# A change to a kernel

A Trainium2 kernel in raw Bass for eight cores. Each change is traced through the code before it is run; then its result is given, and at the end why.

## The inputs

From the reference program:

~~~python
kernel_name = 'mk_seq_preln_d1_jaxref_2048_0aeabf'
def setup_inputs(seed: int = 0):
    np.random.seed(seed)
    _w = jnp.asarray
    def _L0_attn_setup():
        import jax, jax.numpy as jnp
        import numpy as np
        D_MODEL = 2048
        NUM_HEADS = 16
        HEAD_DIM = D_MODEL // NUM_HEADS
        key = jax.random.key(seed)
        ks = jax.random.split(key, 6)
        B, T = (4, 2048)
        x = jax.random.normal(ks[0], (B, T, D_MODEL), dtype=jnp.float32)
        s = 1.0 / np.sqrt(D_MODEL)
        Wq = jax.random.normal(ks[1], (D_MODEL, D_MODEL), dtype=jnp.float32) * s
        Wk = jax.random.normal(ks[2], (D_MODEL, D_MODEL), dtype=jnp.float32) * s
        Wv = jax.random.normal(ks[3], (D_MODEL, D_MODEL), dtype=jnp.float32) * s
        Wo = jax.random.normal(ks[4], (D_MODEL, D_MODEL), dtype=jnp.float32) * s
        bo = jax.random.normal(ks[5], (D_MODEL,), dtype=jnp.float32) * 0.01
        return {'x': x, 'Wq': Wq, 'Wk': Wk, 'Wv': Wv, 'Wo': Wo, 'bo': bo}
    _L0_attn_in = _L0_attn_setup()
    def _L0_ffn_setup():
        import jax, jax.numpy as jnp
        import numpy as np
        B, S, H, I, E, TOP_K, NS = (2, 2048, 2048, 1408, 8, 2, 2)
        SI = I * NS
        INIT = 0.02
        key = jax.random.key(seed)
        ks = jax.random.split(key, 9)
        f32 = jnp.float32
        return {'hidden_states': jax.random.normal(ks[0], (B, S, H), f32), 'router_w': jax.random.normal(ks[1], (E, H), f32) * INIT, 'gate_w': jax.random.normal(ks[2], (E, H, I), f32) * INIT, 'up_w': jax.random.normal(ks[3], (E, H, I), f32) * INIT, 'down_w': jax.random.normal(ks[4], (E, I, H), f32) * INIT, 's_gate_w': jax.random.normal(ks[5], (H, SI), f32) * INIT, 's_gate_b': jnp.zeros((SI,), f32), 's_up_w': jax.random.normal(ks[6], (H, SI), f32) * INIT, 's_up_b': jnp.zeros((SI,), f32), 's_down_w': jax.random.normal(ks[7], (SI, H), f32) * INIT, 's_down_b': jnp.zeros((H,), f32)}
    _L0_ffn_in = _L0_ffn_setup()
    _d = {
        "L0_attn_x": _L0_attn_in["x"],
        "L0_attn_Wq": _L0_attn_in["Wq"],
        "L0_attn_Wk": _L0_attn_in["Wk"],
        "L0_attn_Wv": _L0_attn_in["Wv"],
        "L0_attn_Wo": _L0_attn_in["Wo"],
        "L0_attn_bo": _L0_attn_in["bo"],
        "L0_ffn_router_w": _L0_ffn_in["router_w"],
        "L0_ffn_gate_w": _L0_ffn_in["gate_w"],
        "L0_ffn_up_w": _L0_ffn_in["up_w"],
        "L0_ffn_down_w": _L0_ffn_in["down_w"],
        "L0_ffn_s_gate_w": _L0_ffn_in["s_gate_w"],
        "L0_ffn_s_gate_b": _L0_ffn_in["s_gate_b"],
        "L0_ffn_s_up_w": _L0_ffn_in["s_up_w"],
        "L0_ffn_s_up_b": _L0_ffn_in["s_up_b"],
        "L0_ffn_s_down_w": _L0_ffn_in["s_down_w"],
        "L0_ffn_s_down_b": _L0_ffn_in["s_down_b"],
    }
    _x0 = _d["L0_attn_x"]
    _d["L0_attn_x"] = jax.random.normal(jax.random.fold_in(jax.random.key(seed), 1), (2, 8192, 2048), dtype=_x0.dtype)
    del _x0
    return _d
~~~

## The kernel

This version passes the check below. Parts that the changes do not touch are left out, as marked.

~~~python
import numpy as np
from contextlib import ExitStack
import concourse.bass as bass
import concourse.mybir as mybir
from concourse.bass_utils import run_bass_kernel_spmd
F32 = mybir.dt.float32
BF16 = mybir.dt.bfloat16
AF = mybir.ActivationFunctionType
ALU = mybir.AluOpType
AX = mybir.AxisListType.X
B, T, D = 2, 8192, 2048
NE, II, SI = 8, 1408, 2816
NI = II // 128
NSI = SI // 128
ND = D // 128
EPS = 1e-5
ISC = float(1.0 / np.sqrt(128.0))
TCORE = 2048
TH = 1024
NG = 16
NX, NL, NS = 8, 5, 12
NU = (NE + 2) * NI
NDN = (NE + 2) * 16
NWD = NE + 2
def up_index(hf, e, i):
    return hf * NU + e * NI + i
def down_index(hf, e, ut, k):
    return hf * NDN + e * 16 + ut * 2 + k
def build():
    nc = bass.Bass("TRN2", target_bir_lowering=False)
    def din(name, shape):
        return nc.dram_tensor(name, shape, F32, kind="ExternalInput").ap()
# ... lines 33 to 51 left out
    out = nc.dram_tensor("out", [TCORE, D], F32, kind="ExternalOutput").ap()
    qT_d = nc.dram_tensor("qT_d", [512, T], BF16, kind="Internal").ap()
    kT_d = nc.dram_tensor("kT_d", [512, T], BF16, kind="Internal").ap()
    v_d = nc.dram_tensor("v_d", [4, 128, T], BF16, kind="Internal").ap()
    scr1_d = nc.dram_tensor("scr1_d", [128, ND * TH], BF16, kind="Internal").ap()
    top = ExitStack()
    def sem(name):
        return top.enter_context(nc.semaphore("s_" + name))
    def sems(name, n):
        return [sem(f"{name}{i}") for i in range(n)]
    s_const, s_rw, s_wqkv, s_ones = sem("const"), sem("rw"), sem("wqkv"), sem("ones")
    s_xin = sems("xin", NX)
    s_nm, s_sd, s_ln = sem("nm"), sem("sd"), sem("ln")
    s_tr, s_lnT, s_mm, s_qkv = sem("tr"), sem("lnT"), sem("mm"), sem("qkv")
    s_st = sems("st", NS)
    s_qld, s_kld, s_vld = sem("qld"), sem("kld"), sem("vld")
    s_sc, s_ex, s_pv, s_lnd, s_rec = sem("sc"), sem("ex"), sem("pv"), sem("lnd"), sem("rec")
    s_ctx, s_ctr, s_scr, s_spill = sem("ctx"), sem("ctr"), sem("scr"), sem("spill")
    s_wo = sems("wo", ND)
    s_bo, s_rl = sem("bo"), sem("rl")
    s_res = sems("res", 8)
    s_op, s_oadd = sem("op"), sem("oadd")
    s_nm2, s_sd2, s_ln2 = sem("nm2"), sem("sd2"), sem("ln2")
    s_tr2, s_ln2T, s_lg, s_lgc, s_sel = sem("tr2"), sem("ln2T"), sem("lg"), sem("lgc"), sem("sel")
    s_e1, s_comb, s_ptr, s_cmbT = sem("e1"), sem("comb"), sem("ptr"), sem("cmbT")
    s_crow, s_cbm, s_cb = sem("crow"), sem("cbm"), sem("cb")
    s_gld, s_uld = sems("gld", 2), sems("uld", 2)
    s_dld = sems("dld", NI)
    s_gmm, s_umm, s_act, s_t2 = sem("gmm"), sem("umm"), sem("act"), sem("t2")
    s_dmm, s_dadd, s_sdb = sem("dmm"), sem("dadd"), sem("sdb")
    s_out = sem("out")
    s_vf, s_af = sem("vf"), sem("af")
    def sb(es, name, shape, dt=F32):
        return es.enter_context(nc.sbuf_tensor(name, shape, dt))
    def ps(es, name, shape, dt=F32):
        return es.enter_context(nc.psum_tensor(name, shape, dt))
    identb = sb(top, "identb", [128, 128], BF16)
    identf_sb = sb(top, "identf_sb", [128, 128])
    onesb = sb(top, "onesb", [128, 128], BF16)
    onesf_sb = sb(top, "onesf_sb", [1, 128])
    sgb_sb = sb(top, "sgb_sb", [128, NSI])
    sub_sb = sb(top, "sub_sb", [128, NSI])
    rwT = sb(top, "rwT", [128, ND * NE], BF16)
    eps_c = sb(top, "eps_c", [128, 1])
    with ExitStack() as es:
        wq_sb = sb(es, "wq_sb", [128, 4 * D], BF16)
        wk_sb = sb(es, "wk_sb", [128, 4 * D], BF16)
        wv_sb = sb(es, "wv_sb", [128, 4 * D], BF16)
        xa = [sb(es, f"xa{i}", [128, D]) for i in range(NX)]
        junk = sb(es, "junk", [128, D])
        lntm = [sb(es, f"lntm{i}", [128, D], BF16) for i in range(NL)]
# ... lines 103 to 105 left out
        st_nm = sb(es, "st_nm", [128, 8])
        st_sq = sb(es, "st_sq", [128, 8])
        st_sd = sb(es, "st_sd", [128, 8])
        st_rs = sb(es, "st_rs", [128, 8])
        p1tr = [ps(es, f"p1tr{i}", [128, 1024], BF16) for i in range(4)]
        p1mm = [ps(es, f"p1mm{i}", [128, 512]) for i in range(2)]
    s1h = [sb(top, f"s1h{i}", [128, D]) for i in range(8)]
    combT = sb(top, "combT", [128, TH])
    with ExitStack() as es:
        scrT = [sb(es, f"scrT{i}", [128, ND * TH], BF16) for i in range(2)]
        with ExitStack() as e2:
            qT = sb(e2, "qT", [128, T], BF16)
            kT = sb(e2, "kT", [128, T], BF16)
            v_tm = sb(e2, "v_tm", [128, T], BF16)
            wT = [sb(e2, f"wT{i}", [128, 1024], BF16) for i in range(2)]
            ctx_sb = [sb(e2, f"ctx{i}", [128, 1024], BF16) for i in range(2)]
            lnD = sb(e2, "lnD", [128, 1024])
            recip = sb(e2, "recip", [128, 1024])
            psS = [ps(e2, f"psS{i}", [128, 1024]) for i in range(2)]
            ps_sums = ps(e2, "ps_sums", [128, 1024])
            ps_ctx = ps(e2, "ps_ctx", [128, 1024])
    vtA = [psS[0][:, 0:64].bitcast(BF16), psS[0][:, 512:576].bitcast(BF16)]
    with ExitStack() as es:
        scr = sb(es, "scr", [128, ND * TH], BF16)
        wo_sb = [sb(es, f"wo{i}", [128, D], BF16) for i in range(ND)]
        bo_sb = sb(es, "bo_sb", [1, D])
        psP = [ps(es, f"psP{i}", [128, D]) for i in range(2)]
    with ExitStack() as es:
        ln2T = sb(es, "ln2T", [128, ND * TH], BF16)
        silu_sb = sb(es, "silu_sb", [128, TH])
        with ExitStack() as e4:
            ln2tm = [sb(e4, f"ln2tm{i}", [128, D], BF16) for i in range(8)]
            junk2 = sb(e4, "junk2", [128, D])
# ... lines 139 to 145 left out
            comb = [sb(e4, f"comb{i}", [128, 8]) for i in range(2)]
            p4tr = [ps(e4, f"p4tr{i}", [128, 1024], BF16) for i in range(4)]
            ps_lg = [ps(e4, f"ps_lg{i}", [128, 512]) for i in range(2)]
            ps_pt = ps(e4, "ps_pt", [128, 512])
        A = sb(es, "A_sb", [128, NI * TH], BF16)
        u7 = sb(es, "u7", [128, TH])
        wd_sb = sb(es, "wd_sb", [128, NI * D], BF16)
        row = sb(es, "row", [1, D])
        cb_sb = sb(es, "cb_sb", [128, TH])
        gw_r = [sb(es, f"gw{i}", [128, D], BF16) for i in range(2)]
        uw_r = [sb(es, f"uw{i}", [128, D], BF16) for i in range(2)]
        psG = [ps(es, f"psG{i}", [128, TH]) for i in range(2)]
        psU = [ps(es, f"psU{i}", [128, TH]) for i in range(2)]
    def out_rows(hf, ut):
        base = 1024 * hf + 512 * (ut // 4) + (ut % 4)
        return slice(base, base + 509, 4)
    def sync_program(sy):
        def load_x(g):
            for k in range(4):
                tt = 4 * g + k
                if tt >= NX:
                    sy.wait_ge(s_ln, tt - NX + 1)
                sy.dma_start(out=xa[tt % NX][:], in_=x[128 * tt:128 * (tt + 1), :]).then_inc(s_xin[tt % NX], 16)
        def store_qkv(g):
            for j in range(12):
                sy.wait_ge(s_qkv, 12 * g + j + 1)
                if j < 8:
                    dst = (qT_d, kT_d)[j // 4]
                    sy.dma_start(out=dst[128 * (j % 4):128 * (j % 4 + 1), 512 * g:512 * (g + 1)],
                                 in_=stage[j][:]).then_inc(s_st[j], 16)
                else:
                    tt = 4 * g + j - 8
                    for hl in range(4):
                        sy.dma_start(out=v_d[hl][:, 128 * tt:128 * (tt + 1)],
                                     in_=stage[j][:, 128 * hl:128 * (hl + 1)]).then_inc(s_st[j], 16)
        load_x(0)
        load_x(1)
        for g in range(NG):
            if g + 2 < NG:
                load_x(g + 2)
            store_qkv(g)
        for j in range(NS):
            sy.wait_ge(s_st[j], (16 if j < 8 else 64) * NG)
        for h in range(4):
            if h > 0:
                sy.wait_ge(s_sc, 512 * h)
            sy.dma_start(out=qT[:], in_=qT_d[128 * h:128 * (h + 1), :]).then_inc(s_qld, 16)
            sy.dma_start(out=kT[:], in_=kT_d[128 * h:128 * (h + 1), :]).then_inc(s_kld, 16)
            if h > 0:
                sy.wait_ge(s_pv, 512 * h)
            sy.dma_start(out=v_tm[:], in_=v_d[h]).then_inc(s_vld, 16)
        sy.wait_ge(s_scr, 256)
        sy.dma_start(out=scr1_d, in_=scrT[1][:]).then_inc(s_spill, 16)
        for hf in range(2):
            if hf == 1:
                sy.wait_ge(s_dadd, NDN)
                sy.wait_ge(s_dmm, NDN)
                sy.dma_start(out=scr[:], in_=scr1_d).then_inc(s_rl, 16)
            sy.dma_start(out=bo_sb[:], in_=bo_row).then_inc(s_bo, 16)
            if hf == 1:
                sy.wait_ge(s_out, 128)
            for ut in range(8):
                sy.dma_start(out=s1h[ut][:], in_=xres[out_rows(hf, ut), :]).then_inc(s_res[ut], 16)
            for e in range(NE):
                if e == 0:
                    sy.wait_ge(s_cmbT, 8 * (hf + 1))
                else:
                    sy.wait_ge(s_cbm, 8 * hf + e)
                sy.dma_start(out=row[0:1, 0:TH], in_=combT[e:e + 1, :]).then_inc(s_crow, 16)
            sy.wait_ge(s_cbm, 8 * (hf + 1))
            sy.dma_start(out=row[:], in_=sdb).then_inc(s_sdb, 16)
        sy.wait_ge(s_out, 256)
    def pool_program(g):
        for dst, src in ((identb, identf), (identf_sb, identf), (onesf_sb, onesf),
                         (sgb_sb, sgb_t), (sub_sb, sub_t)):
            g.dma_start(out=dst[:], in_=src).then_inc(s_const, 16)
        for w_sb, w_in in ((wq_sb, wq), (wk_sb, wk)):
            for oc in range(4):
                g.dma_start(out=w_sb[:, oc * D:(oc + 1) * D].rearrange("p (d c) -> p d c", c=128),
                            in_=w_in[oc]).then_inc(s_wqkv, 16)
        g.dma_start(out=wv_sb[:].rearrange("p (d c) -> p d c", c=512), in_=wv).then_inc(s_wqkv, 16)
        g.dma_start(out=rwT[:], in_=rwt).then_inc(s_rw, 16)
        def load_up(u, src_g, src_u):
            if u >= 2:
                g.wait_ge(s_umm, u - 1)
            g.dma_start(out=gw_r[u % 2][:].rearrange("p (d c) -> p d c", c=128),
                        in_=src_g).then_inc(s_gld[u % 2], 16)
            g.dma_start(out=uw_r[u % 2][:].rearrange("p (d c) -> p d c", c=128),
                        in_=src_u).then_inc(s_uld[u % 2], 16)
        for hf in range(2):
            if hf == 0:
                g.wait_ge(s_scr, 256)
                g.wait_ge(s_spill, 16)
            else:
                g.wait_ge(s_dadd, NDN)
                g.wait_ge(s_dmm, NDN)
            for d in range(ND):
                g.dma_start(out=wo_sb[d][:], in_=wo[d]).then_inc(s_wo[d], 16)
            for e in range(NE):
                for i in range(NI):
                    if i == 0 and e == 0:
                        g.wait_ge(s_cmbT, 8 * (hf + 1))
                    load_up(up_index(hf, e, i), gw[e, i], uw[e, i])
                    if i == 0 and e > 0:
                        g.wait_ge(s_dmm, down_index(hf, e, 0, 0))
                    g.dma_start(out=wd_sb[:, i * D:(i + 1) * D], in_=dw[e, i]).then_inc(s_dld[i], 16)
# ... lines 252 to 257 left out
    def tensor_program(t):
        t.wait_ge(s_const, 80)
        def transposes(g):
            for d in range(ND):
                n = 16 * g + d
                if n >= 4:
                    t.wait_ge(s_lnT, n - 3)
                for k in range(4):
                    tt = 4 * g + k
                    if d == 0:
                        t.wait_ge(s_ln, tt + 1)
                    ins = t.transpose(p1tr[d % 4][:, 128 * k:128 * (k + 1)],
                                      lntm[tt % NL][:, 128 * d:128 * (d + 1)], identb[:])
                ins.then_inc(s_tr, 1)
        def project(g):
            for j in range(12):
                n = 12 * g + j
                if n >= 2:
                    t.wait_ge(s_qkv, n - 1)
                for d in range(ND):
                    if j == 0:
                        t.wait_ge(s_lnT, 16 * g + d + 1)
                    act = lnT[g % 2][:, 512 * d:512 * (d + 1)]
                    if j < 8:
                        w_sb = (wq_sb, wk_sb)[j // 4]
                        lhs = w_sb[:, (j % 4) * D + 128 * d:(j % 4) * D + 128 * (d + 1)]
                        ins = t.matmul(p1mm[n % 2][:], lhs, act, start=(d == 0), stop=(d == ND - 1))
                    else:
                        k = j - 8
                        ins = t.matmul(p1mm[n % 2][:], lnT[g % 2][:, 512 * d + 128 * k:512 * d + 128 * (k + 1)],
                                       wv_sb[:, 512 * d:512 * (d + 1)], start=(d == 0), stop=(d == ND - 1))
                ins.then_inc(s_mm, 1)
        transposes(0)
        t.wait_ge(s_wqkv, 144)
        for g in range(NG):
            project(g)
            if g + 1 < NG:
                transposes(g + 1)
        def ctx_transposes(c):
            t.wait_ge(s_ctx, c + 1)
            t.wait_ge(s_ex, 64 * (c + 1))
            for dl in range(8):
                n = 8 * c + dl
                if n >= 2:
                    t.wait_ge(s_scr, n - 1)
                t.transpose(vtA[dl % 2][:], ctx_sb[c % 2][:, 128 * dl:128 * (dl + 1)], identb[:]).then_inc(s_ctr, 1)
        for h in range(4):
            for qc in range(8):
                c = 8 * h + qc
                if qc > 0:
                    ctx_transposes(c - 1)
                def scores(j):
                    n = 64 * c + j
                    if n >= 2:
                        t.wait_ge(s_ex, n - 1)
                    if j == 0:
                        t.wait_ge(s_scr, 8 * c)
                        if qc == 0:
                            t.wait_ge(s_qld, 16 * (h + 1))
                            t.wait_ge(s_kld, 16 * (h + 1))
                    for n2 in range(2):
                        ins = t.matmul(psS[j % 2][:, 512 * n2:512 * (n2 + 1)], kT[:, 128 * j:128 * (j + 1)],
                                       qT[:, 1024 * qc + 512 * n2:1024 * qc + 512 * (n2 + 1)],
                                       start=True, stop=True)
                    ins.then_inc(s_sc, 1)
                scores(0)
                scores(1)
                for j in range(64):
                    t.wait_ge(s_ex, 64 * c + j + 1)
                    if j == 0:
                        if qc == 0:
                            t.wait_ge(s_vld, 16 * (h + 1))
                        if c > 0:
                            t.wait_ge(s_lnd, c)
                            t.wait_ge(s_ctx, c)
                    for n2 in range(2):
                        t.matmul(ps_sums[:, 512 * n2:512 * (n2 + 1)], onesb[:],
                                 wT[j % 2][:, 512 * n2:512 * (n2 + 1)], start=(j == 0), stop=(j == 63))
                    for n2 in range(2):
                        ins = t.matmul(ps_ctx[:, 512 * n2:512 * (n2 + 1)], v_tm[:, 128 * j:128 * (j + 1)],
                                       wT[j % 2][:, 512 * n2:512 * (n2 + 1)], start=(j == 0), stop=(j == 63))
                    ins.then_inc(s_pv, 1)
                    if j + 2 < 64:
                        scores(j + 2)
            ctx_transposes(8 * h + 7)
        for hf in range(2):
            t.wait_ge(s_bo, 16 * (hf + 1))
            if hf == 0:
                t.wait_ge(s_scr, 256)
                t.wait_ge(s_lnd, 32)
                t.wait_ge(s_ctx, 32)
            else:
                t.wait_ge(s_rl, 16)
                t.wait_ge(s_dadd, NDN)
            for ut in range(8):
                n = 8 * hf + ut
                if ut >= 2:
                    t.wait_ge(s_oadd, n - 1)
                for q in range(4):
                    t.matmul(psP[ut % 2][:, 512 * q:512 * (q + 1)], onesf_sb[:],
                             bo_sb[0:1, 512 * q:512 * (q + 1)], start=True, stop=False)
                for d in range(ND):
                    if ut == 0:
                        t.wait_ge(s_wo[d], 16 * (hf + 1))
                    src = scrT[0] if hf == 0 else scr
                    for q in range(4):
                        ins = t.matmul(psP[ut % 2][:, 512 * q:512 * (q + 1)],
                                       src[:, d * TH + 128 * ut:d * TH + 128 * (ut + 1)],
                                       wo_sb[d][:, 512 * q:512 * (q + 1)], start=False, stop=(d == ND - 1))
                ins.then_inc(s_op, 1)
            t.wait_ge(s_oadd, 8 * (hf + 1))
            if hf == 0:
                t.wait_ge(s_rw, 16)
            for ut in range(8):
                n = 8 * hf + ut
                t.wait_ge(s_ln2, n + 1)
                for d in range(ND):
# ... lines 375 to 377 left out
                    t.transpose(p4tr[m % 4][:, 0:128], ln2tm[ut][:, 128 * d:128 * (d + 1)],
                                identb[:]).then_inc(s_tr2, 1)
                if ut >= 1:
                    t.wait_ge(s_comb, n)
# ... lines 382 to 386 left out
                for d in range(ND):
                    t.wait_ge(s_ln2T, 16 * n + d + 1)
                    ins = t.matmul(ps_lg[ut % 2][:, 0:8], ln2T[:, d * TH + 128 * ut:d * TH + 128 * (ut + 1)],
                                   rwT[:, 8 * d:8 * (d + 1)], start=(d == 0), stop=(d == ND - 1))
                ins.then_inc(s_lg, 1)
# ... lines 392 to 431 left out
            for e in range(NE):
# ... lines 433 to 441 left out
                for i in range(NI):
                    up(up_index(hf, e, i))
                down(e, False)
            for ih in range(2):
                t.wait_ge(s_dadd, down_index(hf, NE + ih, 0, 0))
# ... lines 447 to 451 left out
    def scalar_program(s):
        fences = [0]
        def own(ins):
            fences[0] += 1
            ins.then_inc(s_af, 1)
            s.wait_ge(s_af, fences[0])
        s.wait_ge(s_ones, 1)
        def squares(g):
            p = 4 * (g % 2)
            s.wait_ge(s_nm, g + 1)
            for k in range(4):
                own(s.activation(junk[:], xa[(4 * g + k) % NX][:], AF.Square,
                                 bias=st_nm[:, p + k:p + k + 1], accum_out=st_sq[:, p + k:p + k + 1]))
            for k in range(4):
                ins = s.activation(st_sd[:, p + k:p + k + 1], st_sq[:, p + k:p + k + 1], AF.Sqrt,
                                   scale=1.0 / D, bias=eps_c[:])
            ins.then_inc(s_sd, 1)
        def evacuate(g):
            for j in range(12):
                n = 12 * g + j
                s.wait_ge(s_mm, n + 1)
                if g > 0:
                    s.wait_ge(s_st[j], (16 if j < 8 else 64) * g)
                s.activation(stage[j][:], p1mm[n % 2][:], AF.Copy).then_inc(s_qkv, 1)
        squares(0)
        for g in range(NG):
            if g + 1 < NG:
                squares(g + 1)
            evacuate(g)
        for c in range(32):
            for j in range(64):
                n = 64 * c + j
                s.wait_ge(s_sc, n + 1)
                if n >= 2:
                    s.wait_ge(s_pv, n - 1)
                s.activation(wT[j % 2][:], psS[j % 2][:], AF.Exp, scale=ISC).then_inc(s_ex, 1)
            s.wait_ge(s_pv, 64 * (c + 1))
            s.activation(lnD[:], ps_sums[:], AF.Ln).then_inc(s_lnd, 1)
            s.wait_ge(s_lnd, c + 1)
            if c > 0:
                s.wait_ge(s_ctx, c)
            s.activation(recip[:], lnD[:], AF.Exp, scale=-1.0).then_inc(s_rec, 1)
        for hf in range(2):
            for grp in range(4):
                s.wait_ge(s_nm2, 4 * hf + grp + 1)
                for ut in (2 * grp, 2 * grp + 1):
                    own(s.activation(junk2[:], s1h[ut][:], AF.Square, bias=s2[:, 8 + ut:9 + ut],
                                     accum_out=s2[:, 16 + ut:17 + ut]))
                for ut in (2 * grp, 2 * grp + 1):
                    ins = s.activation(s2[:, 24 + ut:25 + ut], s2[:, 16 + ut:17 + ut], AF.Sqrt,
                                       scale=1.0 / D, bias=eps_c[:])
                ins.then_inc(s_sd2, 1)
            for ut in range(8):
                p = ut % 2
                s.wait_ge(s_sel, 8 * hf + ut + 1)
                s.activation(e1t[p][:], lg[p][:], AF.Exp, bias=cstat[p][:, 1:2]).then_inc(s_e1, 1)
            s.wait_ge(s_cmbT, 8 * (hf + 1))
            for e in range(NE):
# ... lines 510 to 524 left out
    def vector_program(v):
        fences = [0]
        def own(ins):
            fences[0] += 1
            ins.then_inc(s_vf, 1)
            v.wait_ge(s_vf, fences[0])
        v.memset(onesb[:], 1.0)
        v.memset(eps_c[:], EPS).then_inc(s_ones, 1)
        def norm(g):
            p = 4 * (g % 2)
            for k in range(4):
                tt = 4 * g + k
                v.wait_ge(s_xin[tt % NX], 16 * (tt // NX + 1))
            if g >= 2:
                v.wait_ge(s_sd, g - 1)
            for k in range(4):
                ins = v.reduce_sum(st_sr[:, p + k:p + k + 1], xa[(4 * g + k) % NX][:], axis=AX)
            own(ins)
            ins = v.tensor_scalar_mul(st_nm[:, p:p + 4], st_sr[:, p:p + 4], -1.0 / D)
            ins.then_inc(s_nm, 1)
            v.wait_ge(s_sd, g + 1)
            own(v.reciprocal(st_rs[:, p:p + 4], st_sd[:, p:p + 4]))
            for k in range(4):
                tt = 4 * g + k
                if tt >= NL:
                    v.wait_ge(s_tr, 16 * ((tt - NL) // 4 + 1))
                v.tensor_scalar(lntm[tt % NL][:], xa[tt % NX][:], st_nm[:, p + k:p + k + 1],
                                st_rs[:, p + k:p + k + 1], ALU.add, ALU.mult).then_inc(s_ln, 1)
            if g >= 2:
                v.wait_ge(s_mm, 12 * (g - 1))
            for d in range(ND):
                v.wait_ge(s_tr, 16 * g + d + 1)
                v.tensor_copy(lnT[g % 2][:, 512 * d:512 * (d + 1)], p1tr[d % 4][:, 0:512]).then_inc(s_lnT, 1)
        for g in range(NG):
            norm(g)
        def scr_copies(c):
            h, qc = c // 8, c % 8
            for dl in range(8):
                v.wait_ge(s_ctr, 8 * c + dl + 1)
                col = (8 * (qc % 2) + dl) * TH + 512 * (h % 2) + 128 * (qc // 2)
                v.tensor_copy(scrT[h // 2][:, col:col + 128], vtA[dl % 2][:]).then_inc(s_scr, 1)
        for h in range(4):
            for qc in range(8):
                c = 8 * h + qc
                if qc > 0:
                    scr_copies(c - 1)
                v.wait_ge(s_rec, c + 1)
                if c >= 2:
                    v.wait_ge(s_ctr, 8 * (c - 1))
                v.tensor_mul(ctx_sb[c % 2][:], ps_ctx[:], recip[:]).then_inc(s_ctx, 1)
            scr_copies(8 * h + 7)
        for hf in range(2):
            for ut in range(8):
                n = 8 * hf + ut
                v.wait_ge(s_op, n + 1)
                v.wait_ge(s_res[ut], 16 * (hf + 1))
                v.tensor_tensor(s1h[ut][:], s1h[ut][:], psP[ut % 2][:], ALU.add).then_inc(s_oadd, 1)
            v.wait_ge(s_oadd, 8 * (hf + 1))
            for grp in range(4):
                a, b = 2 * grp, 2 * grp + 2
                for ut in (a, a + 1):
                    ins = v.reduce_sum(s2[:, ut:ut + 1], s1h[ut][:], axis=AX)
                own(ins)
                v.tensor_scalar_mul(s2[:, 8 + a:8 + b], s2[:, a:b], -1.0 / D).then_inc(s_nm2, 1)
                v.wait_ge(s_sd2, 4 * hf + grp + 1)
                own(v.reciprocal(s2[:, 32 + a:32 + b], s2[:, 24 + a:24 + b]))
                for ut in (a, a + 1):
                    v.tensor_scalar(ln2tm[ut][:], s1h[ut][:], s2[:, 8 + ut:9 + ut],
                                    s2[:, 32 + ut:33 + ut], ALU.add, ALU.mult).then_inc(s_ln2, 1)
            own(v.memset(pad[:], 0.0))
            for ut in range(8):
                n, p = 8 * hf + ut, ut % 2
                for d in range(ND):
                    m = 16 * n + d
                    v.wait_ge(s_tr2, m + 1)
                    v.tensor_copy(ln2T[:, d * TH + 128 * ut:d * TH + 128 * (ut + 1)],
                                  p4tr[m % 4][:, 0:128]).then_inc(s_ln2T, 1)
                if ut >= 1:
# ... lines 603 to 606 left out
                v.wait_ge(s_lgc, n + 1)
                own(v.max(out=top8[p][:], in_=lg[p][:]))
                v.tensor_scalar_mul(cstat[p][:, 1:2], top8[p][:, 0:1], -1.0)
                own(v.tensor_single_scalar(cstat[p][:, 0:1], top8[p][:, 2:3], top8[p][:, 1:2], ALU.add))
                own(v.tensor_scalar_mul(cstat[p][:, 0:1], cstat[p][:, 0:1], 0.5))
                own(v.tensor_scalar_sub(sel[p][:], lg[p][:], cstat[p][:, 0:1]))
                own(v.tensor_scalar_mul(sel[p][:], sel[p][:], 1e7))
                own(v.tensor_scalar_min(sel[p][:], sel[p][:], 1.0))
                v.tensor_scalar_max(sel[p][:], sel[p][:], 0.0).then_inc(s_sel, 1)
                v.wait_ge(s_sel, n + 1)
# ... lines 617 to 624 left out
            def add_down(e):
                for ut in range(8):
                    pair = psG if ut % 2 == 0 else psU
                    for k in range(2):
                        n = down_index(hf, e, ut, k)
                        v.wait_ge(s_dmm, n + 1)
                        if n % NDN >= 16:
                            v.wait_ge(s_dadd, n - 15)
                        v.tensor_tensor(s1h[ut][:, 1024 * k:1024 * (k + 1)], s1h[ut][:, 1024 * k:1024 * (k + 1)],
                                        pair[k][:], ALU.add).then_inc(s_dadd, 1)
            for e in range(NE):
                c = 8 * hf + e
# ... lines 637 to 640 left out
                for i in range(NI):
# ... lines 642 to 644 left out
                    own(v.tensor_mul(silu_sb[:], silu_sb[:], psU[u % 2][:]))
                    v.tensor_mul(A[:, i * TH:(i + 1) * TH], silu_sb[:], cb_sb[:]).then_inc(s_t2, 1)
                add_down(e)
            for ih in range(2):
                for i in range(NI):
                    u = up_index(hf, NE + ih, i)
                    v.wait_ge(s_act, u + 1)
                    v.tensor_mul(A[:, i * TH:(i + 1) * TH], silu_sb[:], u7[:]).then_inc(s_t2, 1)
                add_down(NE + ih)
    with nc.Block() as blk:
# ... lines 655 to 667 left out
    def restage_w(w):
        noc = w.shape[1] // 128
        return np.ascontiguousarray(w.reshape(ND, 128, noc, 128).transpose(2, 1, 0, 3))
# ... lines 671 to 690 left out
def kernel(**inputs):
    nc = build()
    in_maps = [_restage(inputs, c) for c in range(8)]
    res = run_bass_kernel_spmd(nc, in_maps, core_ids=list(range(8)))
    out = np.empty((B, T, D), np.float32)
    for c in range(8):
        b, qd = c // 4, c % 4
        out[b, TCORE * qd:TCORE * (qd + 1)] = res.results[c]["out"]
    return out
~~~

## The check

Each version is built for the chip and then run in the instruction-level simulator with its race detector on. The run must end, and the outputs must be finite and agree with the reference within bounds. A version can fail by a data race, a semaphore race, a deadlock, NaN or inf, wrong values, a read of memory that it has not written, or a refusal by the build. The simulator fills memory that was never written with NaN and refuses most reads of bytes that still belong to an earlier tile.

## Change 1, to the kernel above

~~~diff
--- before.py
+++ after.py
@@ -22,6 +22,20 @@
 NU = (NE + 2) * NI
 NDN = (NE + 2) * 16
 NWD = NE + 2
+NCH = 64
+GSIZE = (3,) * 20 + (2, 2)
+GBASE = tuple(sum(GSIZE[:i]) for i in range(22))
+NGP = 22
+NW = 6
+POOL_GROUPS = (2, 5, 8, 11, 14, 17)
+DVE_GROUPS = tuple(i for i in range(20) if i not in POOL_GROUPS)
+PV_SLOTS = tuple((() if i < 3 else (i - 3,) if i < 7 else (4, 5) if i == 7 else (i - 2,) if i < 11
+                  else (9, 10) if i == 11 else (i - 1,) if i < 15 else (14, 15) if i == 15 else (i,))
+                 for i in range(22))
+def dve_adds(n):
+    return 13 * (n // NGP) + max(DVE_GROUPS.index(n % NGP), 1)
+def pool_adds(n):
+    return 6 * (n // NGP) + POOL_GROUPS.index(n % NGP) + 1
 def up_index(hf, e, i):
     return hf * NU + e * NI + i
 def down_index(hf, e, ut, k):
@@ -64,8 +78,9 @@
     s_nm, s_sd, s_ln = sem("nm"), sem("sd"), sem("ln")
     s_tr, s_lnT, s_mm, s_qkv = sem("tr"), sem("lnT"), sem("mm"), sem("qkv")
     s_st = sems("st", NS)
-    s_qld, s_kld, s_vld = sem("qld"), sem("kld"), sem("vld")
-    s_sc, s_ex, s_pv, s_lnd, s_rec = sem("sc"), sem("ex"), sem("pv"), sem("lnd"), sem("rec")
+    s_qld, s_kld, s_vld = sems("qld", 4), sems("kld", 2), sems("vld", 2)
+    s_sc, s_ex, s_pv = sem("sc"), sem("ex"), sem("pv")
+    s_vadd, s_padd, s_pred, s_red, s_sum = sem("vadd"), sem("padd"), sem("pred"), sem("red"), sem("sum")
     s_ctx, s_ctr, s_scr, s_spill = sem("ctx"), sem("ctr"), sem("scr"), sem("spill")
     s_wo = sems("wo", ND)
     s_bo, s_rl = sem("bo"), sem("rl")
@@ -80,7 +95,7 @@
     s_gmm, s_umm, s_act, s_t2 = sem("gmm"), sem("umm"), sem("act"), sem("t2")
     s_dmm, s_dadd, s_sdb = sem("dmm"), sem("dadd"), sem("sdb")
     s_out = sem("out")
-    s_vf, s_af = sem("vf"), sem("af")
+    s_vf, s_af, s_gf = sem("vf"), sem("af"), sem("gf")
     def sb(es, name, shape, dt=F32):
         return es.enter_context(nc.sbuf_tensor(name, shape, dt))
     def ps(es, name, shape, dt=F32):
@@ -93,6 +108,7 @@
     sub_sb = sb(top, "sub_sb", [128, NSI])
     rwT = sb(top, "rwT", [128, ND * NE], BF16)
     eps_c = sb(top, "eps_c", [128, 1])
+    ones_sq = sb(top, "ones_sq", [128, 128])
     with ExitStack() as es:
         wq_sb = sb(es, "wq_sb", [128, 4 * D], BF16)
         wk_sb = sb(es, "wk_sb", [128, 4 * D], BF16)
@@ -109,22 +125,24 @@
         st_rs = sb(es, "st_rs", [128, 8])
         p1tr = [ps(es, f"p1tr{i}", [128, 1024], BF16) for i in range(4)]
         p1mm = [ps(es, f"p1mm{i}", [128, 512]) for i in range(2)]
+    with ExitStack() as es:
+        kT = [sb(es, f"kT{i}", [128, T], BF16) for i in range(2)]
+        v_tm = [sb(es, f"v_tm{i}", [128, T], BF16) for i in range(2)]
+        qr = [sb(es, f"qr{i}", [128, 512], BF16) for i in range(4)]
+        scrT = [sb(es, f"scrT{i}", [128, ND * TH], BF16) for i in range(2)]
+        wT = [sb(es, f"wT{i}", [128, 1536], BF16) for i in range(NW)]
+        acc_v = sb(es, "acc_v", [128, 1536])
+        acc_p = sb(es, "acc_p", [128, 1536])
+        red_v = sb(es, "red_v", [128, 512])
+        red_p = sb(es, "red_p", [128, 512])
+        recip = sb(es, "recip", [128, 512])
+        ctx_sb = [sb(es, f"ctx{i}", [128, 512], BF16) for i in range(2)]
+        psS = [ps(es, f"psS{i}", [128, 1536]) for i in range(2)]
+        ps_ctx = ps(es, "ps_ctx", [128, 512])
+        ps_aux = ps(es, "ps_aux", [128, 512])
+    vt = ps_aux[:, 0:256].bitcast(BF16)
     s1h = [sb(top, f"s1h{i}", [128, D]) for i in range(8)]
     combT = sb(top, "combT", [128, TH])
-    with ExitStack() as es:
-        scrT = [sb(es, f"scrT{i}", [128, ND * TH], BF16) for i in range(2)]
-        with ExitStack() as e2:
-            qT = sb(e2, "qT", [128, T], BF16)
-            kT = sb(e2, "kT", [128, T], BF16)
-            v_tm = sb(e2, "v_tm", [128, T], BF16)
-            wT = [sb(e2, f"wT{i}", [128, 1024], BF16) for i in range(2)]
-            ctx_sb = [sb(e2, f"ctx{i}", [128, 1024], BF16) for i in range(2)]
-            lnD = sb(e2, "lnD", [128, 1024])
-            recip = sb(e2, "recip", [128, 1024])
-            psS = [ps(e2, f"psS{i}", [128, 1024]) for i in range(2)]
-            ps_sums = ps(e2, "ps_sums", [128, 1024])
-            ps_ctx = ps(e2, "ps_ctx", [128, 1024])
-    vtA = [psS[0][:, 0:64].bitcast(BF16), psS[0][:, 512:576].bitcast(BF16)]
     with ExitStack() as es:
         scr = sb(es, "scr", [128, ND * TH], BF16)
         wo_sb = [sb(es, f"wo{i}", [128, D], BF16) for i in range(ND)]
@@ -186,15 +204,24 @@
             store_qkv(g)
         for j in range(NS):
             sy.wait_ge(s_st[j], (16 if j < 8 else 64) * NG)
-        for h in range(4):
-            if h > 0:
-                sy.wait_ge(s_sc, 512 * h)
-            sy.dma_start(out=qT[:], in_=qT_d[128 * h:128 * (h + 1), :]).then_inc(s_qld, 16)
-            sy.dma_start(out=kT[:], in_=kT_d[128 * h:128 * (h + 1), :]).then_inc(s_kld, 16)
-            if h > 0:
-                sy.wait_ge(s_pv, 512 * h)
-            sy.dma_start(out=v_tm[:], in_=v_d[h]).then_inc(s_vld, 16)
-        sy.wait_ge(s_scr, 256)
+        def load_kv(h):
+            if h >= 2:
+                sy.wait_ge(s_sc, 16 * NGP * (h - 1))
+            sy.dma_start(out=kT[h % 2][:], in_=kT_d[128 * h:128 * (h + 1), :]).then_inc(s_kld[h % 2], 16)
+            if h >= 2:
+                sy.wait_ge(s_pv, 16 * NGP * (h - 1))
+            sy.dma_start(out=v_tm[h % 2][:], in_=v_d[h]).then_inc(s_vld[h % 2], 16)
+        for c in range(NCH):
+            h, qc = c // 16, c % 16
+            if c >= 4:
+                sy.wait_ge(s_sc, NGP * (c - 3))
+            sy.dma_start(out=qr[c % 4][:], in_=qT_d[128 * h:128 * (h + 1), 512 * qc:512 * (qc + 1)]).then_inc(
+                s_qld[c % 4], 16)
+            if c == 0:
+                load_kv(0)
+            if qc == 4 and h < 3:
+                load_kv(h + 1)
+        sy.wait_ge(s_scr, NCH)
         sy.dma_start(out=scr1_d, in_=scrT[1][:]).then_inc(s_spill, 16)
         for hf in range(2):
             if hf == 1:
@@ -225,6 +252,24 @@
                             in_=w_in[oc]).then_inc(s_wqkv, 16)
         g.dma_start(out=wv_sb[:].rearrange("p (d c) -> p d c", c=512), in_=wv).then_inc(s_wqkv, 16)
         g.dma_start(out=rwT[:], in_=rwt).then_inc(s_rw, 16)
+        def own(ins, n):
+            ins.then_inc(s_gf, 1)
+            g.wait_ge(s_gf, n)
+        for c in range(NCH):
+            for k, grp in enumerate(POOL_GROUPS):
+                n = NGP * c + grp
+                g.wait_ge(s_ex, n + 1)
+                if k == 0:
+                    ins = g.tensor_copy(acc_p[:], wT[n % NW][:])
+                else:
+                    ins = g.tensor_tensor(acc_p[:], acc_p[:], wT[n % NW][:], ALU.add)
+                ins.then_inc(s_padd, 1)
+                g.wait_ge(s_padd, pool_adds(n))
+            if c > 0:
+                g.wait_ge(s_red, c)
+            own(g.tensor_tensor(red_p[:], acc_p[:, 0:512], acc_p[:, 512:1024], ALU.add), c + 1)
+            g.tensor_tensor(red_p[:], red_p[:], acc_p[:, 1024:1536], ALU.add).then_inc(s_pred, 1)
+            g.wait_ge(s_pred, c + 1)
         def load_up(u, src_g, src_u):
             if u >= 2:
                 g.wait_ge(s_umm, u - 1)
@@ -234,7 +279,6 @@
                         in_=src_u).then_inc(s_uld[u % 2], 16)
         for hf in range(2):
             if hf == 0:
-                g.wait_ge(s_scr, 256)
                 g.wait_ge(s_spill, 16)
             else:
                 g.wait_ge(s_dadd, NDN)
@@ -293,59 +337,70 @@
             project(g)
             if g + 1 < NG:
                 transposes(g + 1)
+        def scores(n):
+            c, grp = n // NGP, n % NGP
+            h = c // 16
+            if n >= 2:
+                t.wait_ge(s_ex, n - 1)
+            if grp == 0:
+                t.wait_ge(s_qld[c % 4], 16 * (c // 4 + 1))
+                if c % 16 == 0:
+                    t.wait_ge(s_kld[h % 2], 16 * (h // 2 + 1))
+            for u in range(GSIZE[grp]):
+                j = GBASE[grp] + u
+                ins = t.matmul(psS[n % 2][:, 512 * u:512 * (u + 1)], kT[h % 2][:, 128 * j:128 * (j + 1)],
+                               qr[c % 4][:], start=True, stop=True)
+            ins.then_inc(s_sc, 1)
+        def values(n):
+            c, grp = n // NGP, n % NGP
+            h = c // 16
+            t.wait_ge(s_ex, n + 1)
+            if grp == 0:
+                if c % 16 == 0:
+                    t.wait_ge(s_vld[h % 2], 16 * (h // 2 + 1))
+                if c > 0:
+                    t.wait_ge(s_ctx, c)
+            for u in range(GSIZE[grp]):
+                j = GBASE[grp] + u
+                ins = t.matmul(ps_ctx[:], v_tm[h % 2][:, 128 * j:128 * (j + 1)], wT[n % NW][:, 512 * u:512 * (u + 1)],
+                               start=(j == 0), stop=(j == 63))
+            ins.then_inc(s_pv, 1)
+        def sums_of_group(n):
+            t.wait_ge(s_ex, n + 1)
+            if n % NGP == 20 and n > NGP:
+                t.wait_ge(s_scr, n // NGP)
+            for u in range(2):
+                t.matmul(ps_aux[:], onesb[:], wT[n % NW][:, 512 * u:512 * (u + 1)],
+                         start=(n % NGP == 20 and u == 0), stop=False)
+        def sums_end(c):
+            t.wait_ge(s_red, c + 1)
+            t.matmul(ps_aux[:], ones_sq[:], red_v[:], start=False, stop=True).then_inc(s_sum, 1)
         def ctx_transposes(c):
             t.wait_ge(s_ctx, c + 1)
-            t.wait_ge(s_ex, 64 * (c + 1))
-            for dl in range(8):
-                n = 8 * c + dl
-                if n >= 2:
-                    t.wait_ge(s_scr, n - 1)
-                t.transpose(vtA[dl % 2][:], ctx_sb[c % 2][:, 128 * dl:128 * (dl + 1)], identb[:]).then_inc(s_ctr, 1)
-        for h in range(4):
-            for qc in range(8):
-                c = 8 * h + qc
-                if qc > 0:
+            for k in range(4):
+                ins = t.transpose(vt[:, 128 * k:128 * (k + 1)], ctx_sb[c % 2][:, 128 * k:128 * (k + 1)], identb[:])
+            ins.then_inc(s_ctr, 1)
+        scores(0)
+        scores(1)
+        for c in range(NCH):
+            for grp in range(NGP):
+                n = NGP * c + grp
+                if n + 2 < NGP * NCH:
+                    scores(n + 2)
+                if grp == 0 and c > 0:
+                    sums_end(c - 1)
+                if grp == 5 and c > 0:
                     ctx_transposes(c - 1)
-                def scores(j):
-                    n = 64 * c + j
-                    if n >= 2:
-                        t.wait_ge(s_ex, n - 1)
-                    if j == 0:
-                        t.wait_ge(s_scr, 8 * c)
-                        if qc == 0:
-                            t.wait_ge(s_qld, 16 * (h + 1))
-                            t.wait_ge(s_kld, 16 * (h + 1))
-                    for n2 in range(2):
-                        ins = t.matmul(psS[j % 2][:, 512 * n2:512 * (n2 + 1)], kT[:, 128 * j:128 * (j + 1)],
-                                       qT[:, 1024 * qc + 512 * n2:1024 * qc + 512 * (n2 + 1)],
-                                       start=True, stop=True)
-                    ins.then_inc(s_sc, 1)
-                scores(0)
-                scores(1)
-                for j in range(64):
-                    t.wait_ge(s_ex, 64 * c + j + 1)
-                    if j == 0:
-                        if qc == 0:
-                            t.wait_ge(s_vld, 16 * (h + 1))
-                        if c > 0:
-                            t.wait_ge(s_lnd, c)
-                            t.wait_ge(s_ctx, c)
-                    for n2 in range(2):
-                        t.matmul(ps_sums[:, 512 * n2:512 * (n2 + 1)], onesb[:],
-                                 wT[j % 2][:, 512 * n2:512 * (n2 + 1)], start=(j == 0), stop=(j == 63))
-                    for n2 in range(2):
-                        ins = t.matmul(ps_ctx[:, 512 * n2:512 * (n2 + 1)], v_tm[:, 128 * j:128 * (j + 1)],
-                                       wT[j % 2][:, 512 * n2:512 * (n2 + 1)], start=(j == 0), stop=(j == 63))
-                    ins.then_inc(s_pv, 1)
-                    if j + 2 < 64:
-                        scores(j + 2)
-            ctx_transposes(8 * h + 7)
+                if grp >= 20:
+                    sums_of_group(n)
+                for k in PV_SLOTS[grp]:
+                    values(NGP * c + k)
+        sums_end(NCH - 1)
+        ctx_transposes(NCH - 1)
         for hf in range(2):
             t.wait_ge(s_bo, 16 * (hf + 1))
             if hf == 0:
-                t.wait_ge(s_scr, 256)
-                t.wait_ge(s_lnd, 32)
-                t.wait_ge(s_ctx, 32)
+                t.wait_ge(s_scr, NCH)
             else:
                 t.wait_ge(s_rl, 16)
                 t.wait_ge(s_dadd, NDN)
@@ -478,19 +533,17 @@
             if g + 1 < NG:
                 squares(g + 1)
             evacuate(g)
-        for c in range(32):
-            for j in range(64):
-                n = 64 * c + j
-                s.wait_ge(s_sc, n + 1)
-                if n >= 2:
-                    s.wait_ge(s_pv, n - 1)
-                s.activation(wT[j % 2][:], psS[j % 2][:], AF.Exp, scale=ISC).then_inc(s_ex, 1)
-            s.wait_ge(s_pv, 64 * (c + 1))
-            s.activation(lnD[:], ps_sums[:], AF.Ln).then_inc(s_lnd, 1)
-            s.wait_ge(s_lnd, c + 1)
-            if c > 0:
-                s.wait_ge(s_ctx, c)
-            s.activation(recip[:], lnD[:], AF.Exp, scale=-1.0).then_inc(s_rec, 1)
+        for n in range(NGP * NCH):
+            s.wait_ge(s_sc, n + 1)
+            old = n - NW
+            if old >= 0:
+                s.wait_ge(s_pv, old + 1)
+                if old % NGP in POOL_GROUPS:
+                    s.wait_ge(s_padd, pool_adds(old))
+                elif old % NGP in DVE_GROUPS:
+                    s.wait_ge(s_vadd, dve_adds(old))
+            w = 512 * GSIZE[n % NGP]
+            s.activation(wT[n % NW][:, 0:w], psS[n % 2][:, 0:w], AF.Exp, scale=ISC).then_inc(s_ex, 1)
         for hf in range(2):
             for grp in range(4):
                 s.wait_ge(s_nm2, 4 * hf + grp + 1)
@@ -529,6 +582,7 @@
             ins.then_inc(s_vf, 1)
             v.wait_ge(s_vf, fences[0])
         v.memset(onesb[:], 1.0)
+        v.memset(ones_sq[:], 1.0)
         v.memset(eps_c[:], EPS).then_inc(s_ones, 1)
         def norm(g):
             p = 4 * (g % 2)
@@ -557,22 +611,42 @@
                 v.tensor_copy(lnT[g % 2][:, 512 * d:512 * (d + 1)], p1tr[d % 4][:, 0:512]).then_inc(s_lnT, 1)
         for g in range(NG):
             norm(g)
-        def scr_copies(c):
-            h, qc = c // 8, c % 8
-            for dl in range(8):
-                v.wait_ge(s_ctr, 8 * c + dl + 1)
-                col = (8 * (qc % 2) + dl) * TH + 512 * (h % 2) + 128 * (qc // 2)
-                v.tensor_copy(scrT[h // 2][:, col:col + 128], vtA[dl % 2][:]).then_inc(s_scr, 1)
-        for h in range(4):
-            for qc in range(8):
-                c = 8 * h + qc
-                if qc > 0:
-                    scr_copies(c - 1)
-                v.wait_ge(s_rec, c + 1)
-                if c >= 2:
-                    v.wait_ge(s_ctr, 8 * (c - 1))
-                v.tensor_mul(ctx_sb[c % 2][:], ps_ctx[:], recip[:]).then_inc(s_ctx, 1)
-            scr_copies(8 * h + 7)
+        def add_groups(c, lo, hi):
+            for k in range(lo, hi):
+                n = NGP * c + DVE_GROUPS[k]
+                v.wait_ge(s_ex, n + 1)
+                if k == 0:
+                    continue
+                first = wT[(n - 1) % NW] if k == 1 else acc_v
+                v.tensor_tensor(acc_v[:], first[:], wT[n % NW][:], ALU.add).then_inc(s_vadd, 1)
+                v.wait_ge(s_vadd, dve_adds(n))
+        def turn(c):
+            h, qc = c // 16, c % 16
+            dst = scrT[h // 2][:].rearrange("p (d t) -> p d t", t=TH)
+            off = 512 * (h % 2) + 128 * (qc // 4)
+            v.wait_ge(s_ctr, c + 1)
+            v.tensor_copy(dst[:, 4 * (qc % 4):4 * (qc % 4) + 4, off:off + 128],
+                          vt.rearrange("p (d t) -> p d t", t=128)).then_inc(s_scr, 1)
+        for c in range(NCH):
+            add_groups(c, 0, 4)
+            if c > 0:
+                turn(c - 1)
+            add_groups(c, 4, 14)
+            if c > 0:
+                v.wait_ge(s_sum, c)
+            own(v.tensor_tensor(red_v[:], acc_v[:, 0:512], acc_v[:, 512:1024], ALU.add))
+            own(v.tensor_tensor(red_v[:], red_v[:], acc_v[:, 1024:1536], ALU.add))
+            v.wait_ge(s_pred, c + 1)
+            v.tensor_tensor(red_v[:], red_v[:], red_p[:], ALU.add).then_inc(s_red, 1)
+            v.wait_ge(s_sum, c + 1)
+            if c > 0:
+                v.wait_ge(s_ctx, c)
+            own(v.reciprocal(recip[:], ps_aux[:]))
+            v.wait_ge(s_pv, NGP * (c + 1))
+            if c >= 2:
+                v.wait_ge(s_ctr, c - 1)
+            v.tensor_mul(ctx_sb[c % 2][:], ps_ctx[:], recip[:]).then_inc(s_ctx, 1)
+        turn(NCH - 1)
         for hf in range(2):
             for ut in range(8):
                 n = 8 * hf + ut
~~~

### Trace

1. The diff in order.
- Constants: 22 groups per chunk, 64 chunks, six wT slots, PV_SLOTS, `dve_adds`, `pool_adds`.
- Semaphores: `s_qld` x4, `s_kld` x2, `s_vld` x2; new vadd, padd, pred, red, sum, gf; lnd and rec go.
- `ones_sq`, 512 bytes at top.
- A new attention scope; `s1h` and `combT` are now allocated after it.
- Sync: loads per 512-query chunk.
- Pool: adds and reductions; its `s_scr` wait goes.
- Tensor: scores, values, sums, transposes. Scalar: one exp loop. Vector: adds, reciprocal, `turn`.

2. Constants. GSIZE gives 20*3+2*2 = 64 key blocks. PV_SLOTS: 3→0, 6→3, 7→(4,5), 8→6, 10→8, 11→(9,10), 12→11, 15→(14,15), 16→16, 21→21; all of 0..21 occur once, ascending. DVE_GROUPS holds 14 groups, so 13 adds a chunk, since k=0 does `continue`; `max(index, 1)` makes group 0 share add 1, which reads it. Pool makes 6 a chunk. Counts agree.

3. Space. The MoE phase is largest: s1h 65536 + combT 4096 + ln2T 32768 + silu 4096 + A 22528 + u7 4096 + wd 45056 + row 8192 + cb 4096 + gw 8192 + uw 8192 = 206848. Top is 256+512+256+512+88+88+256+4+512 = 2484. The total of 209332 is under about 208 KiB, with about 3,500 to spare. Attention needs about 170 KiB. PSUM: psS 2x3 banks, ps_ctx 1, ps_aux 1: exactly 8.

4. Are s1h and combT safe on attention's bytes? s1h (64 KiB) lands on kT and v_tm, combT (4 KiB) on the four qr. The first writer is the xres load, which sync issues after `sy.wait_ge(s_scr, NCH)`. The 64th increment is `turn(63)`, after `ctx_transposes(63)`, which follows every matmul on the tensor queue; matmuls complete in program order per the Trainium skill's TensorE page. scr falls on scrT[0] but is loaded only at hf 1. wo_sb covers scrT[1], wT, both acc tiles and red_v: 32+18+6+6+2 = 64 KiB.

5. Pool drops its `s_scr` wait before loading wo. Does `s_spill` cover it? The spill DMA is issued only after `s_scr` reaches 64, and its completion also ends the read of scrT[1]. bo_sb falls on red_p, recip and ctx_sb, and sync issues it after the same wait. Vector consumed `s_pred` 64 before that, so Pool's last write is included. Covered.

6. Entry from phase 1. Sync has waited for every `s_st`, so all evacuations, projections and norms are done before the first qr/kT load; `scores(0)` waits on `s_qld[0]` and `s_kld[0]`. That also protects psS[1], which lies over p1mm. wT, acc and red writers all come after `s_sc` or `s_ex`. ones_sq is memset before the eps_c memset that raises `s_ones`; Vector's queue is FIFO, scalar waits on it, and tensor passes `s_ex` first.

7. wT slots. Exp n overwrites slot n%6 after `s_pv` old+1 and either padd or vadd. n=6: old 0, needs pv 1 and vadd 1. n=8: old 2, padd 1. n=26: old 20, pv only; its other reader, `sums_of_group(20)`, is issued before `values(20)` in the same trip, so pv covers it. Groups 0..19 write all 1536 columns, so Pool and Vector never read a short slot.

8. Can the ring deadlock? At chunk c, grp 7, `scores(9)` needs exp 7, hence pv 1, issued at slot 4. At grp 10, exp 10 needs pv 4, from slot 7. At the chunk boundary grp 0 needs exp 0 only, whose old is group 16, finished; then `sums_end(c-1)` waits `s_red`, which needs Vector and Pool adds of exps already done. `values(0)` at slot 3 waits `s_ctx` c; Vector needs `s_sum` (issued at grp 0) and pv 22c (issued). Vector then adds groups 0,1,3,4 and waits in `turn(c-1)` for transposes at grp 5, reached after exp 5, whose old is group 21: no Vector add needed. Exp 6 needs only vadd 1 of the chunk, exp 8 a Pool add; Pool is held only by `s_red` c, already given. It runs through.

9. ps_aux is one bank used three ways. Sums start at group 20 after `s_scr` ≥ c, so `turn(c-1)` has read vt; for c=0 nothing precedes. Only group 20, u=0 has start; group 21 and `sums_end` accumulate, with no transpose between, since transposes sit at grp 5. Vector reads after `s_sum`. Transposes wait `s_ctx` c+1, later than the reciprocal, which `own` fences. No two engines meet in the bank. ps_ctx: `values(0)` waits `s_ctx`, the multiply waits all 22 pv.

10. Vector and Pool same-engine hazards. Each acc_v add waits on its own count; red_v is fenced twice, its third add is ordered by `s_sum` before reuse. recip waits `s_ctx` c, ctx_sb[c%2] waits `s_ctr` c-1. acc_p is rewritten after `s_pred`; red_p after `s_red` c. Accumulators are F32, so bf16 inputs lose nothing; Pool touches SBUF only.

11. Loads. qr[c%4] waits `s_sc` 22(c-3), chunk c-4 scored. load_kv(2) at c=20 waits sc 352 and pv 352, the end of chunk 15, already behind. One DMA in flight per semaphore.

12. Layout. Old block index 8qc+dl, d = index%16, row 128*(index//16); new index 4qc+k gives d = 4(qc%4)+k, off 128*(qc//4). Same places. Denominator: groups 0..19 via red_v, 20 and 21 via onesb; all 64 blocks once.

13. Left-out lines of the Pool, scalar and vector programs are not judged. Nothing found. The riskiest access is the shared ps_aux bank, closed by `t.wait_ge(s_scr, n // NGP)` and `t.wait_ge(s_ctx, c + 1)`. The forecast is a pass.

Verdict before the run: it passes the check (chance of passing: 85 in 100).

### Result

The version passed the check. It also gave the right result on a Trainium2 chip.

## Why change 1 passed

A near version failed with a data race:

~~~text
RaceCondition: Single-core race (core 0)
WRITE(acc_p) without proper synchronization with prior op READ(acc_p) which is Pool instruction #27, but this WRITE is only synchronized with Pool instructions through #26.
Prior Instruction I-988 :  PL TensorTensor out=[dt.float32@red_p_set:[[512, 128], [1, 512]]] in=[dt.float32@red_p_set:[[512, 128], [1, 512]], dt.float32@acc_p_set+1024:[[1536, 128], [1, 512]]] op=AluOpType.add  update:S[s_pred]++1
Current Instruction I-990 :  PL TensorCopy out=[dt.float32@acc_p_set:[[1536, 128], [1, 1536]]] in=[dt.bfloat16@wT0_set:[[1536, 128], [1, 1536]]]  update:S[s_padd]++1
~~~

From that version to this one:

~~~diff
--- before.py
+++ after.py
@@ -270,4 +270,5 @@
             own(g.tensor_tensor(red_p[:], acc_p[:, 0:512], acc_p[:, 512:1024], ALU.add), c + 1)
             g.tensor_tensor(red_p[:], red_p[:], acc_p[:, 1024:1536], ALU.add).then_inc(s_pred, 1)
+            g.wait_ge(s_pred, c + 1)
         def load_up(u, src_g, src_u):
             if u >= 2:
@@ -639,4 +640,6 @@
             v.tensor_tensor(red_v[:], red_v[:], red_p[:], ALU.add).then_inc(s_red, 1)
             v.wait_ge(s_sum, c + 1)
+            if c > 0:
+                v.wait_ge(s_ctx, c)
             own(v.reciprocal(recip[:], ps_aux[:]))
             v.wait_ge(s_pv, NGP * (c + 1))
~~~

The riskiest place is the turn of a chunk on Pool. The last reduction, `g.tensor_tensor(red_p[:], red_p[:], acc_p[:, 1024:1536], ALU.add).then_inc(s_pred, 1)`, still reads `acc_p` when the next trip's `g.tensor_copy(acc_p[:], wT[n % NW][:])` overwrites all 1536 columns.

Between the two stands only `g.wait_ge(s_ex, n + 1)`. Through the exp loop's `s.wait_ge(s_padd, pool_adds(old))` it reaches Pool's adds of the earlier trip, but not its reductions. `g.wait_ge(s_red, c)` comes after the six adds, too late. The passing version has `g.wait_ge(s_pred, c + 1)` straight after the reduction. The other differing line, `v.wait_ge(s_ctx, c)`, concerns `recip` on Vector, which the message does not name.

The near version lacks it. Its message names that pair: I-988, which reads `acc_p_set+1024`, and I-990, the TensorCopy, ordered only through #26, likely the first reduction, fenced by `own(..., c + 1)`.

The deciding rule comes from the message: the detector takes no order from Pool's program order, so a write after a read needs a wait or an explicit drain between them. The Trainium skill's GPSIMD page likewise says consecutive Pool instructions are no barrier between cores. Here both operands show all 128 partitions, so each core would rewrite what it had itself read; no chip run of the near version is shown.

The trace in hindsight. The forecast was right. Step 10 decided it: "acc_p is rewritten after `s_pred`" is exactly the order the near version lacked.

In step 8, "exp 7, hence pv 1" and "exp 10 needs pv 4" hold as group numbers, and the issuing slots 4 and 7 fit that reading. Read as counts of `s_pv`, as step 7 writes them, they would be one short: by `s.wait_ge(s_pv, old + 1)`, exp 7 has old 1 and waits for 2, exp 10 has old 4 and waits for 5. Its conclusion stands either way.

The space total of 209332 bytes, the 13 vector and 6 Pool adds a chunk, and the bank count of 8 recount correctly. The pass settles the ring and the shared `ps_aux` bank for the simulator; the chip's right result was reported separately. Step 3's "The MoE phase is largest" rests partly on left-out lines, since the allocations of `lnT` and `stage` in phase 1 are not printed.

To carry over. When a loop on Pool reuses an accumulator, check that the last reader of one trip is waited for, on its own semaphore or on a count raised only after it is complete, or that an explicit drain follows it, before the first write of the next, since a wait placed later in the trip or on a count that does not follow that reader does not order that pair.
